# Image-and-text attention encoder followed by a top-feature mixture of experts

A Trainium2 kernel in raw Bass, and a series of changes to it. Each change is traced through the code, then its result is given.

The kernel embeds 16 images with their text, runs attention on each, and passes the 1808 tokens through experts that each keep the top 96 of 192 features, then through a closing MLP. PE fills PSUM banks, ACT drains most of them, DVE ranks features and forms products, Pool normalises and weighs, and SP moves tiles. The list `FIRST` orders 38 attention stages of images 0 to 2, and later stages, gates and expert units are placed on numbered steps, 16 to a block. Each engine runs its own queue, and counted semaphores such as `att_done`, `misc_out`, `att_norm`, `gated` and `gu_out` order them. The counts awaited come from dictionaries such as `NTH`, `MISC_NTH` and `GU_NTH`, built from the same lists.

## The inputs

The reference program's inputs, by name, type and shape:

~~~text
x: float32 [16, 3, 96, 96]
txt: float32 [16, 77, 192]
L0_tok_proj_w: float32 [192, 768]
L0_tok_proj_b: float32 [192]
L0_attn_w_qkv: float32 [192, 576]
L0_attn_b_qkv: float32 [576]
L0_attn_scale: float32 [12]
L0_attn_w_proj: float32 [192, 192]
L0_attn_b_proj: float32 [192]
L0_ffn_posembed: float32 [16, 192]
L0_ffn_pos_w: float32 [192, 192]
L0_ffn_pos_b: float32 [192]
L0_ffn_gate_w: float32 [192, 192]
L0_ffn_gate_b: float32 [192]
L0_ffn_eg_w: float32 [16, 96, 192]
L0_ffn_eu_w: float32 [16, 96, 192]
L0_ffn_ed_w: float32 [16, 192, 192]
L0_ffn_sg_w: float32 [192, 384]
L0_ffn_su_w: float32 [192, 384]
L0_ffn_sd_w: float32 [384, 192]
L0_ffn_ln_g: float32 [192]
L0_ffn_ln_b: float32 [192]
L0_ffn_m1_w: float32 [192, 192]
L0_ffn_m1_b: float32 [192]
L0_ffn_m2_w: float32 [192, 192]
L0_ffn_m2_b: float32 [192]
~~~

## The kernel

This version passes the check below. Parts that the changes do not touch are left out, as marked.

~~~python
from contextlib import ExitStack
import concourse.bass as bass
from concourse import mybir
F32 = mybir.dt.float32
BF16 = mybir.dt.bfloat16
U16 = mybir.dt.uint16
ALU = mybir.AluOpType
ACT = mybir.ActivationFunctionType
AX_X = mybir.AxisListType.X
IMAGES, CHANNELS, SIDE, PATCH = 16, 3, 96, 16
PATCHES = (SIDE // PATCH) ** 2
TEXT = 77
TOK = PATCHES + TEXT
TOKENS = IMAGES * TOK
PDIM = CHANNELS * PATCH * PATCH
PCH = PDIM // 128
D = 192
HALF = D // 2
HEADS, DH = 12, 16
HG = HEADS // 4
EXPERTS = 16
TOP = D // 2
ROUNDS = TOP // 8
SHARED = 2 * D
GRP = 4
BPT = EXPERTS // GRP
COLS = GRP * TOP
TILE = 128
OCT = 16
PER = TILE // OCT
LO, HI = 16, D // 16
TILES = TOKENS // TILE
REST = TOKENS - TILES * TILE
PACK = TILE // REST
BANDS = EXPERTS // PACK
assert REST == OCT and PACK == PER
LOW_P = 32
CODE_K = 2 * PER + 1
REST_UNITS = SHARED // D + BANDS
UNITS = EXPERTS + SHARED // D
NEG = -3.0e38
MASKED = -1.0e30
EPS1, EPS2 = 1e-5, 1e-6
QUADS = TILE // 32
PICKS = 8
TABLE = 16 * PER * 2
LAST = BPT * TILES
AFTER = OCT * (LAST + 1)
MISC_B, XG_B, GU_B, Y_B, CODE_B = 0, 3, 4, 5, 6
LOOK_B = 1, 2
def tile_of(n):
    return (0, 0) if n == 0 else ((n - 1) // BPT + 1, (n - 1) % BPT)
STAGES = ["embed", "turn_x", "q", "k", "v", "s0", "s1", "s2", "t0", "t1", "t2", "mix", "turn_o", "proj", "turn_h"]
GAP = {"turn_x": 4, "t0": 9, "turn_o": 4, "turn_h": 4}
PERIOD = 58
AHEAD = 3
FREE = {None: [0, 2, 4, 6, 8, 10, 12, 14], 0: [1, 5, 7, 9, 11, 13, 15], 1: [1, 5, 7, 13],
        2: [1, 5, 7, 9, 11, 13, 15], 3: [1, 5, 7, 9, 11, 13, 15]}
FIRST = [(0, "embed"), (1, "embed"), (0, "turn_x"), (0, "q"), (0, "k"), (0, "v"), (1, "turn_x"), (0, "s0"), (0, "s1"), (0, "s2"),
         (1, "q"), (0, "t0"), (0, "t1"), (0, "t2"), (0, "mix"), (1, "v"), (0, "turn_o"), (0, "proj"), (1, "k"), (0, "turn_h"),
         (1, "s0"), (1, "s1"), (1, "s2"), (2, "embed"), (1, "t0"), (1, "t1"), (1, "t2"), (2, "turn_x"), (1, "mix"), (2, "q"),
         (1, "turn_o"), (1, "proj"), (2, "k"), (2, "v"), (1, "turn_h"), (2, "s0"), (2, "s1"), (2, "s2")]
FIRST_MORE = {(0, "turn_x"): [(1, "embed")], (0, "s1"): [(0, "s0")], (0, "s2"): [(0, "s1"), (0, "s2")],
              (1, "s1"): [(1, "s0")], (1, "s2"): [(1, "s1"), (1, "s2")], (2, "s2"): [(2, "s0"), (2, "s1"), (2, "s2")]}
REST_OF = ["t0", "t1", "t2", "mix", "turn_o", "proj", "turn_h"]
FIRST_BANKS = [2, XG_B, GU_B, CODE_B, CODE_B + 1, 1]
def attention_steps():
    at, used = {}, set()
    for i in range(AHEAD - 1, IMAGES):
        step = max(at.get((i - 1, "turn_o"), -1) + 1, PERIOD * (i - AHEAD))
        for stage in REST_OF if i < AHEAD else STAGES:
            if stage not in ("embed", "t0") or stage == "t0" and i >= AHEAD:
                step += GAP.get(stage, 2)
            while step in used or step % OCT not in FREE[tile_of(step // OCT)[1] if step >= OCT else None]:
                step += 1
            at[i, stage] = step
            used.add(step)
    return at
ATT_PE = attention_steps()
ORDER = FIRST + sorted(ATT_PE, key=ATT_PE.get)
NTH = {pair: k + 1 for k, pair in enumerate(ORDER)}
ATT_MORE = {}
# ... lines 83 to 87 left out
PE_STAGE = {step: pair for pair, step in ATT_PE.items()}
OUT_STAGE = {step + 1: pair for pair, step in ATT_PE.items()}
MORE_STAGE = {}
for _pair, _step in ATT_MORE.items():
    MORE_STAGE.setdefault(_step, []).append(_pair)
def max_after():
    spots = {(0, 0, 2): 1, (1, 0, 4): 2}
    for i in range(AHEAD, IMAGES):
        rounds = 2 * ROUNDS * (ATT_PE[i, "s2"] + 5 - 8) // OCT + 2 * (2 * ROUNDS)
        block, r = divmod(rounds, 2 * ROUNDS)
        spots[block, r // ROUNDS, r % ROUNDS] = i
    return spots
MAX_AFTER = max_after()
def stored_before(n):
    return [i for i in range(AHEAD - 1, IMAGES) if -(-(ATT_PE[i, "turn_h"] + 1 - 15) // OCT) + 1 == n]
def bank_of(i, stage):
    k = NTH[i, stage] - 1
    return FIRST_BANKS[k % len(FIRST_BANKS)] if k < len(FIRST) else MISC_B
def octet(o):
    return OCT // QUADS * (o % QUADS) + o // QUADS
REST_LIST = [(0, "band", 1), (1, None, 0), (2, None, 1), (3, "band", 0)]
assert len(REST_LIST) == REST_UNITS
def units_of(m):
    first = [(0, None, 0), (1, None, 1)] if m == 0 else []
    return first + [(2 + GRP * m + j, GRP * m + j, None) for j in range(GRP)]
UNIT_SPOTS = {0: [5, 8, 11, 14], 1: [1, 3, 5, 8, 10, 14], 2: [5, 9, 13, 15], 3: [5, 9, 13, 15]}
TAIL_SPOTS = [5, 7, 9, 11]
GATE_SPOTS = {0: {1: (3, 0), 3: (3, 1)}, 1: {}, 2: {3: (0, 0), 7: (0, 1), 11: (1, 0)}, 3: {3: (1, 1), 7: (2, 0), 11: (2, 1)}}
REST_GATES = {3: (2, 0), 7: (2, 1)}
EARLY_SPOTS = {(2, 6): (0, 0), (2, 12): (0, 1), (3, 3): (1, 0), (3, 7): (1, 1), (4, 3): (2, 0), (4, 7): (2, 1)}
TURN = 3
DOWN_LAG = 4
PREPARE = 8
FINAL_PE = {9: 0, 11: 1, 15: 2}
FINAL_ACT = {3: "y", 4: "square", 6: "norm", 10: "zt", 12: "st1", 16: "out"}
FINAL_POOL = {3: 0, 4: 1, 12: 2, 17: 3}
def block_no(t, g):
    return 0 if t == 0 else BPT * (t - 1) + g + 1
def unit_steps():
    at = {}
    for n in range(1, LAST + 2):
        t, g = tile_of(n)
        tm, units = (t if g else t - 1), units_of((g - 1) % BPT)
        if tm == 0:
            units = REST_LIST
        for (u, e, half), spot in zip(units, TAIL_SPOTS if n > LAST else UNIT_SPOTS[g]):
            at[OCT * n + spot] = (tm, u, e, half)
    return at
def gate_steps():
    at = {OCT * 0 + o: (1,) + pair for o, pair in REST_GATES.items()}
    at.update({OCT * n + o: (2,) + pair for (n, o), pair in EARLY_SPOTS.items()})
    for n in range(1, LAST + 1):
        t, g = tile_of(n)
        for o, (b, pair) in GATE_SPOTS[g].items():
            if (g == 0 or t < TILES) and (t > 1 or g == 0):
                at[OCT * n + o] = (t if g == 0 else t + 1, b, pair)
    return at
def final_steps(offsets):
    return {OCT * block_no(t + 1, 1) + o: (t, what) for t in range(TILES + 1) for o, what in offsets.items()}
UNIT_AT = unit_steps()
GATE_AT = gate_steps()
TURN_AT = {OCT * (n + 1) + TURN: n for n in range(LAST + 1)}
LAST_UNITS = [UNIT_AT[AFTER + spot] for spot in TAIL_SPOTS]
LAST_BANKS = [GU_B, CODE_B, CODE_B + 1, LOOK_B[0]]
FINAL_PE_AT, FINAL_ACT_AT, FINAL_POOL_AT = final_steps(FINAL_PE), final_steps(FINAL_ACT), final_steps(FINAL_POOL)
EARLY_GATES = [(0, 0, 0), (1, 0, 0), (1, 0, 1), (1, 1, 0), (1, 1, 1)]
GU_USES = [("gate",) + use for use in EARLY_GATES]
GU_USES += [use for step, use in sorted([(s, ("gate",) + x) for s, x in GATE_AT.items()] +
                                        [(s, ("unit", x[0], x[1])) for s, x in UNIT_AT.items()])]
GU_NTH = {use: k + 1 for k, use in enumerate(GU_USES)}
MISC_USES = [("stage",) + pair for pair in FIRST]
# ... lines 159 to 161 left out
MISC_NTH = {use: k + 1 for k, use in enumerate(MISC_USES)}
# ... lines 163 to 165 left out
def slots(slot):
    slot(0, 0)
    for t in range(1, TILES + 1):
        for g in range(BPT):
            slot(t, g)
def units_before(t):
    return 0 if t == 0 else REST_UNITS + UNITS * (t - 1)
def pairs_before(t, g):
    return 0 if t == 0 else BANDS // 2 + 2 * (BPT * (t - 1) + g)
def experts_of(n):
    return BANDS if n == 0 else GRP
def start(t):
    return 0 if t == 0 else REST + (t - 1) * TILE
def last_image(t):
    return (REST + TILE * t - 1) // TOK
LN = {pair: k + 1 for k, pair in enumerate(p for p in ORDER if p[1] in ("embed", "proj"))}
SCORED = {pair: k + 1 for k, pair in enumerate(p for p in ORDER if p[1] in ("s0", "s1", "s2"))}
def build(nc, patches, txt, w_patch, b_patch, w_qk, scale, w_v, w_o, pos_t, w_pos, w_gate, b_gate, w_shared,
          w_sdown, w_exp, w_down, w_m1, w_m2, cols, ident_in, place_in, code_in, mask_in, out):
    tok_d = nc.dram_tensor("tok_d", [TOKENS, D], F32, kind="Internal").ap()
    norm_d = nc.dram_tensor("norm_d", [TOKENS, D], F32, kind="Internal").ap()
    normt_d = nc.dram_tensor("normt_d", [HALF, 2, TOKENS], F32, kind="Internal").ap()
    rest_d = nc.dram_tensor("rest_d", [TILE, D], F32, kind="Internal").ap()
    digit_d = nc.dram_tensor("digit_d", [2, 2, 2, TILE, COLS], BF16, kind="Internal").ap()
    with ExitStack() as ctx:
        def sb(name, shape, dt=F32):
            return ctx.enter_context(nc.sbuf_tensor(name, shape, dt))
        def sem(name):
            return ctx.enter_context(nc.semaphore(name))
# ... lines 195 to 209 left out
        ps = ctx.enter_context(nc.psum_tensor("ps", [128, 8, 512], F32))
# ... lines 211 to 316 left out
        ZEROED_FIRST, ZEROED, QK_IN, POS_IN, PE_IN, CONSTS, LATE = 7, 7, 32, 32, 32, 16, 16 * 10
        def code_base(n, a):
            return 64 * (n % 2) + LOW_P * a
        def turn_view(i, stage):
            return ps[0:HALF, bank_of(i, stage), 0:256].rearrange("p (k j) -> p k j", k=2)[:, :, 0:TOK]
        def expert_load(t, m):
            return 1 + 2 * (t - 1) + m // 2
        def stage_out(i, stage):
            return MISC_NTH["stage", i, stage]
        def keys_of(t, g, pair):
            return GU_NTH["gate", t, g, pair]
        with nc.Block() as block:
            @block.sync
            def _(sp):
                def load_image(i):
                    if i >= 2:
                        sp.wait_ge(att_done, NTH[i - 2, "embed"])
                    sp.dma_start(patch[:, i % 2], patches[i]).then_inc(patch_in[i % 2], 16)
                    sp.dma_start(text[PATCHES:TOK, i % 2, :], txt[i]).then_inc(text_in[i % 2], 16)
                def store_image(i):
                    at = slice(i * TOK, (i + 1) * TOK)
                    sp.wait_ge(att_norm, LN[i, "proj"])
                    if i == 0:
                        first = hs[0:REST, :]
# ... lines 341 to 345 left out
                    if i == 0:
                        sp.wait_ge(zeroed, ZEROED)
                        build_table(0, 0)
                        build_table(0, 1)
                    sp.wait_ge(misc_out, stage_out(i, "turn_h"))
                    sp.dma_start(normt_d[:, :, at], hst[:]).then_inc(normt_out, 16)
                def load_gate(t):
                    sp.wait_ge(normt_out, 16 * last_image(t) + 16)
                    sp.dma_start(nt_gate[0:HALF, :, :], normt_d[:, :, start(t):start(t) + TILE]).then_inc(nt_gate_in, 16)
                def load_mlp(t):
                    sp.wait_ge(normt_out, 16 * last_image(t) + 16)
                    sp.dma_start(nt_mlp[:], normt_d[:, :, start(t):start(t) + TILE]).then_inc(nt_mlp_in, 16)
                def load_resid(t):
                    sp.wait_ge(tok_out, 16 * last_image(t) + 16)
                    many = REST if t == 0 else TILE
                    sp.dma_start(resid[0:many, :], tok_d[start(t):start(t) + many, :]).then_inc(resid_in, 16)
                def load_experts(first, par, used=0):
                    if used:
                        sp.wait_ge(gate_up, used)
                    sp.dma_start(wexp[:, par], w_exp[:, first:first + GRP, :]).then_inc(weights_in[par], 16)
                    if used:
                        sp.wait_ge(downed, used)
                    sp.dma_start(wdown[:, par], w_down[:, first:first + GRP, :, :]).then_inc(weights_in[par], 16)
# ... lines 369 to 419 left out
                sp.dma_start(patch[:, 0], patches[0]).then_inc(patch_in[0], 16)
                sp.dma_start(wpatch[:], w_patch).then_inc(embed_in, 16)
                sp.dma_start(text[PATCHES:TOK, 0, :], txt[0]).then_inc(text_in[0], 16)
                sp.dma_start(bpatch[:], b_patch).then_inc(embed_in, 16)
                sp.wait_ge(embed_in, 32)
                load_image(1)
                sp.dma_start(mask_f, mask_in.rearrange("p h j -> p (h j)")).then_inc(mask_in_s, 16)
                sp.dma_start(wv[:], w_v).then_inc(v_in, 16)
                sp.dma_start(wo[:], w_o).then_inc(o_in, 16)
                load_image(2)
                sp.dma_start(codef[0:32], code_in[0:32, 0, :]).then_inc(late_in, 16)
                sp.dma_start(codef[32:64], code_in[32:64, 1, :]).then_inc(late_in, 16)
                sp.dma_start(codef[64:96], code_in[0:32, 0, :]).then_inc(late_in, 16)
                sp.dma_start(codef[96:128], code_in[32:64, 1, :]).then_inc(late_in, 16)
                sp.dma_start(placef, place_in).then_inc(late_in, 16)
                sp.dma_start(colv[:], cols[0:HALF, 0:8]).then_inc(late_in, 16)
                sp.dma_start(wm1[:], w_m1).then_inc(late_in, 16)
                sp.dma_start(wm2[:], w_m2).then_inc(late_in, 16)
                sp.dma_start(wshared[:], w_shared).then_inc(late_in, 16)
                sp.dma_start(wsdown[:], w_sdown).then_inc(late_in, 16)
                load_experts(2 * GRP, 0)
                load_experts(3 * GRP, 1)
# ... lines 442 to 447 left out
                slots(slot)
                sp.wait_ge(late_in, LATE)
                sp.wait_ge(fin_ready, TILES + 1)
                sp.dma_start(out[start(TILES):start(TILES) + TILE, :], fin[:]).then_inc(out_last, 16)
                sp.wait_ge(out_done, 16 * TILES)
                sp.wait_ge(out_last, 16)
            @block.vector
            def _(dve):
# ... lines 456 to 461 left out
                nc.vector.memset(kz[:], 0.0).then_inc(zeroed_first, 1)
                nc.vector.memset(nt_packed[HALF:HALF + 1], 1.0).then_inc(zeroed, 1)
                nc.vector.memset(place[:], 0.0).then_inc(zeroed, 1)
                nc.vector.memset(nt_gate[HALF:HALF + 1, :, :], 1.0).then_inc(zeroed, 1)
                nc.vector.memset(st1[HALF:HALF + 1, :, :], 2.0).then_inc(zeroed, 1)
                nc.vector.memset(ps[:, Y_B, 0:D], 0.0).then_inc(zeroed, 1)
                nc.vector.memset(table[:], 0.0).then_inc(zeroed, 1)
                dve.wait_ge(qk_in, QK_IN)
                nc.vector.tensor_tensor(
# ... lines 471 to 475 left out
                nc.vector.tensor_reduce(pstat[:, 0:1], ps[0:EXPERTS, MISC_B, 0:D], AX_X, ALU.max, negate=True).then_inc(pe_max, 1)
                nc.vector.memset(rows[:], 1.0).then_inc(zeroed, 1)
                dve.wait_ge(pe_exp, 1)
                nc.vector.reciprocal(pstat[:, 2:3], pstat[:, 1:2]).then_inc(pe_norm, 1)
                dve.wait_ge(pe_norm, 1)
                nc.vector.tensor_scalar(pe_row, pe_row, pstat[:, 2:3], None, ALU.mult).then_inc(pe_norm, 1)
                def score_max(i):
                    for c in range(HG):
                        dve.wait_ge(misc_out, stage_out(i, f"s{c}"))
                        nc.vector.tensor_reduce(nmax[:, 4 * c:4 * c + 4], score[:, c], AX_X, ALU.max, negate=True).then_inc(att_max, 1)
                def set_gates(experts):
                    for e in experts:
                        for part in range(2):
                            nc.vector.tensor_scalar(wgate[0:HALF, part, e, :], gatew[0:HALF, part, :], pe_col[:, part, e:e + 1],
                                                    None, ALU.mult).then_inc(gates_set, 1)
# ... lines 491 to 493 left out
                set_gates(range(0, EXPERTS // 2))
                dve.wait_ge(misc_out, stage_out(0, "mix"))
                nc.vector.reciprocal(rinv[:], mix[:, :, DH]).then_inc(att_rinv, 1)
                set_gates(range(EXPERTS // 2, EXPERTS))
                LAST_STEP = 2 * (2 * ROUNDS - 1) + 1
                def close_pair(pair):
                    dve.wait_ge(chains[pair], LAST_STEP)
                    dve.sem_clear(chains[pair])
                def close_block(n):
                    many, par = experts_of(n), n % 2
                    last = 1 if many > 2 else 0
                    dve.wait_ge(chains[last], LAST_STEP)
                    if n:
                        dve.wait_ge(plain, n)
                    src = idx[:, par, 0:many].rearrange("p e r -> p (e r)")
                    nc.vector.tensor_scalar(digits[:, 0:many * TOP], src, LO - 1, None, ALU.bitwise_and).then_inc(ranked, 1)
                    dve.sem_clear(chains[last])
                def slot(t, g):
# ... lines 512 to 548 left out
                def low_codes(o):
                    dve.wait_ge(code_done, OCT * LAST + o + 1)
                    if o < 4:
                        dve.wait_ge(picked_ready, OCT * LAST + o - 3)
                    nc.vector.tensor_scalar(code[:, o % 4, 1, :], ps[:, CODE_B + 1, 0:COLS], 0.0, None, ALU.max).then_inc(code_low, 1)
                def pick(o):
                    dve.wait_ge(looked, OCT * LAST + o + 1)
                    if o % QUADS == 0:
                        dve.wait_ge(placed, QUADS * LAST + (o - PICKS) // QUADS + 1)
                    dve.wait_ge(code_low, o + 1)
                    nc.vector.tensor_tensor(picked[:, o % PICKS, :], ps[:, LOOK_B[o % 2], 0:COLS], code[:, o % 4, 1, :],
                                            ALU.mult).then_inc(picked_last, 1)
                def hide_last(j):
# ... lines 562 to 564 left out
                    tanh_of = tanh_s[:, j] if j < 2 else gu_s[:, j - 2, 0]
                    dve.wait_ge(gu_out, GU_NTH["unit", TILES, u])
                    dve.wait_ge(hidden, units_before(TILES) + LAST_UNITS[0][1])
                    for c in range(2):
                        ins = nc.vector.scalar_tensor_tensor(place_of[:, c], tanh_of[:, c], 1.0, gu[:, 0, c], ALU.add, ALU.mult)
# ... lines 570 to 584 left out
                for j in range(len(LAST_UNITS)):
                    hide_last(j)
                dve.wait_ge(tanh_ready, TILES + 1)
                nc.vector.scalar_tensor_tensor(st1[0:HALF], zt[:], 1.0, st1[0:HALF], ALU.add, ALU.mult).then_inc(st1_ready, 1)
                dve.wait_ge(m2_done, TILES + 1)
                dve.wait_ge(resid_in, 16 * TILES + 16)
                dve.wait_ge(out_done, 16 * TILES)
                nc.vector.scalar_tensor_tensor(fin[:], ps[:, MISC_B, 0:D], 0.5, resid[:], ALU.mult, ALU.add).then_inc(fin_ready, 1)
            @block.scalar
            def _(act):
                def attend_out(i, stage):
# ... lines 596 to 600 left out
                    if stage == "turn_x":
                        nc.scalar.activation(xt[0:HALF], turn_view(i, stage), ACT.Copy).then_inc(misc_out, 1)
                    if stage == "q":
                        nc.scalar.activation(qt[:], ps[:, bank, 0:HG * TOK].rearrange("p (c j) -> p c j", c=HG),
                                             ACT.Copy).then_inc(misc_out, 1)
                    if stage == "k":
                        for j in range(4):
# ... lines 608 to 611 left out
                    if stage == "v":
                        nc.scalar.activation(v[:, :, 0:DH], ps[0:TOK, bank, 0:D].rearrange("p (h d) -> p h d", h=HEADS),
                                             ACT.Copy).then_inc(misc_out, 1)
                    if stage[0] == "s":
                        nc.scalar.activation(score[:, int(stage[1])], ps[0:TOK, bank, 0:4 * TOK].rearrange("p (h j) -> p h j", h=4),
                                             ACT.Copy).then_inc(misc_out, 1)
                    if stage in ("t0", "t1", "t2"):
                        c = int(stage[1])
                        nc.scalar.activation(probt[:, 4 * c:4 * c + 4, :], ps[0:TOK, bank, 0:4 * TOK].rearrange("p (h j) -> p h j", h=4),
                                             ACT.Copy).then_inc(misc_out, 1)
                    if stage == "mix":
                        if i:
                            act.wait_ge(att_o, i)
                        nc.scalar.activation(mix[:].rearrange("p h d -> p (h d)"), ps[0:TOK, bank, 0:HEADS * (DH + 1)],
                                             ACT.Copy).then_inc(misc_out, 1)
                    if stage == "turn_o":
                        nc.scalar.activation(ot[0:HALF], turn_view(i, stage), ACT.Copy).then_inc(misc_out, 1)
                    if stage == "proj":
                        if i:
                            act.wait_ge(tok_out, 16 * i)
                        nc.scalar.activation(h2[:], ps[0:TOK, bank, 0:D], ACT.Copy, accum_out=stat[:, 2 * (i % 2) + 1, 0:1]).then_inc(misc_out, 1)
                    if stage == "turn_h":
                        if i:
                            act.wait_ge(normt_out, 16 * i)
                        if i == 1:
                            act.wait_ge(packed, 2)
                        nc.scalar.activation(hst[:], turn_view(i, stage), ACT.Copy).then_inc(misc_out, 1)
                        if i < 2:
                            mine, at = (slice(REST, TOK), 0) if i == 0 else (slice(0, REST + TILE - TOK), TOK - REST)
                            many = mine.stop - mine.start
                            nc.scalar.activation(nt_gate[0:HALF, :, at:at + many], turn_view(i, stage)[:, :, mine],
                                                 ACT.Copy).then_inc(gate_tile, 1)
                def attend_more(i, stage):
                    if stage in ("embed", "proj"):
                        k = 0 if stage == "embed" else 1
                        act.wait_ge(att_mean, LN[i, stage])
                        if k and i:
                            act.wait_ge(norm_out, 16 * i)
                        if k and i == 1:
                            act.wait_ge(rest_out, 16)
                        nc.scalar.activation((hs if k else xn)[:], h2[:] if k else h[:, i % 2, :], ACT.Square, bias=stat[:, 2 * (i % 2) + k, 1:2],
                                             accum_out=stat[:, 2 * (i % 2) + k, 2:3]).then_inc(att_square, 1)
                    if stage[0] == "s":
                        c = int(stage[1])
                        act.wait_ge(att_max, SCORED[i, stage])
                        for j in range(4):
                            ins = nc.scalar.activation(score[:, c][:, j, :], score[:, c][:, j, :], ACT.Exp,
                                                       bias=nmax[:, 4 * c + j:4 * c + j + 1])
                        ins.then_inc(att_exp, 1)
                def keys_out(t, g, pair):
                    bank = MISC_B if (t, g, pair) in EARLY_GATES else GU_B
                    act.wait_ge(gated, pairs_before(t, g) + pair + 1)
                    nc.scalar.activation(keys_rest if t == 0 else keys[:, g, 2 * pair:2 * pair + 2, :],
                                         ps[:, bank, 0:2 * D].rearrange("p (e f) -> p e f", e=2),
                                         ACT.Copy).then_inc(gu_out, 1)
                def turned_out(n):
                    many = experts_of(n)
                    act.wait_ge(x_turned, n + 1)
                    nc.scalar.activation(xwt[:, 0:many], ps[0:TOP, MISC_B, 0:many * TILE].rearrange("p (e j) -> p e j", e=many),
                                         ACT.Copy).then_inc(misc_out, 1)
                def prepare(n):
                    many, par = experts_of(n), n % 2
                    act.wait_ge(ranked, n + 1)
                    if n:
                        act.wait_ge(digits_out, 16 * n)
                    w = many * TOP
                    nc.scalar.activation(dcode[:, 1, 1, 0:w], digits[:, 0:w], ACT.Copy)
                    nc.scalar.activation(whole[:, 0:w], idx[:, par, 0:many].rearrange("p e r -> p (e r)"), ACT.Copy).then_inc(plain, 1)
                    nc.scalar.activation(ntop[:, par, 0:many], vals[:, par, 0:many, 0], ACT.Copy, scale=-1.0).then_inc(negated, 1)
                def exponentials(n, e):
                    par = n % 2
                    if e == 0:
                        act.wait_ge(negated, n + 1)
                        if n >= 2:
                            act.wait_ge(weighted, n - 1)
                    ins = nc.scalar.activation(ew[:, par, e, :], vals[:, par, e, :], ACT.Exp, bias=ntop[:, par, e:e + 1],
                                               accum_out=esum[:, par, e:e + 1])
                    if e == experts_of(n) - 1:
                        ins.then_inc(weights_ready, 1)
                def code_out(n, o):
                    act.wait_ge(code_done, OCT * n + o + 1)
                    if n == LAST:
                        act.wait_ge(looked, OCT * n + o - 3)
                    elif n or o >= 4:
                        act.wait_ge(picked_ready, OCT * n + o - 3)
                    w = experts_of(n) * TOP
                    if n < LAST:
                        nc.scalar.activation(code[:, o % 4, :, 0:w], ps[:, CODE_B:CODE_B + 2, 0:w], ACT.Relu).then_inc(code_ready, 1)
                    else:
                        nc.scalar.activation(code[:, o % 4, 0, :], ps[:, CODE_B, 0:COLS], ACT.Relu).then_inc(code_ready, 1)
                def looked_up(n, o):
                    w = experts_of(n) * TOP
                    act.wait_ge(looked, OCT * n + o + 1)
                    if n or o >= 4:
                        act.wait_ge(picked_ready, OCT * n + o - 3)
                    nc.scalar.activation(looked_s[:, o % 4, 0:w], ps[:, LOOK_B[o % 2], 0:w], ACT.Copy).then_inc(looked_out, 1)
                def step_work(step):
                    n, o = divmod(step, OCT)
# ... lines 710 to 737 left out
                def activate(tm, u, e):
# ... lines 739 to 743 left out
                    if width == TILE:
                        nc.scalar.activation(tanh_s[:, u % 2], gu[:, 0], ACT.Tanh, scale=0.5)
                        nc.scalar.activation(gu_s[:, u % 2], gu, ACT.Copy).then_inc(gu_out, 1)
                    else:
                        nc.scalar.activation(tanh_s[:, u % 2, :, 0:width], gu[:, 0, :, 0:width], ACT.Tanh, scale=0.5)
# ... lines 749 to 751 left out
                def scale_out(n):
                    act.wait_ge(placed, QUADS * n + QUADS)
                    act.wait_ge(inverted, n + 1)
                    if n:
                        act.wait_ge(weighted, n)
                    for e in range(experts_of(n)):
                        ins = nc.scalar.activation(xs[:, e, :], ps[:, XG_B, e * TOP:(e + 1) * TOP], ACT.Copy,
                                                   scale=einv[:, n % 2, e:e + 1])
                    ins.then_inc(scaled, 1)
                def y_taken(t):
                    act.wait_ge(downed, units_before(t + 1))
                    if t:
                        act.wait_ge(yn_ready, t)
                    nc.scalar.activation(y[:], ps[:, Y_B, 0:D], ACT.Copy, scale=0.5, accum_out=st[:, 0:1]).then_inc(y_out, 1)
                def final(t, what):
                    if what == "y":
# ... lines 768 to 771 left out
                    if what == "norm":
                        act.wait_ge(shift_ready, t + 1)
                        nc.scalar.activation(yn[:], y[:], ACT.Identity, scale=st[:, 4:5], bias=st[:, 5:6]).then_inc(yn_ready, 1)
                    if what == "zt":
                        act.wait_ge(y_turned, t + 1)
# ... lines 777 to 779 left out
                        ins.then_inc(misc_out, 1)
                    if what == "st1":
                        act.wait_ge(m1_done, t + 1)
                        for k in range(2):
                            ins = nc.scalar.activation(st1[0:HALF, k, :], ps[0:HALF, MISC_B, k * TILE:(k + 1) * TILE],
                                                       ACT.Identity, bias=colv[:, k:k + 1])
                        ins.then_inc(misc_out, 1)
                        act.wait_ge(misc_out, MISC_NTH["final", t, 1])
                        nc.scalar.activation(zt[:], st1[0:HALF], ACT.Tanh, scale=0.5).then_inc(tanh_ready, 1)
                    if what == "out":
                        act.wait_ge(m2_done, t + 1)
                        if t:
                            act.wait_ge(out_done, 16 * t)
                        nc.scalar.activation(m2s[:], ps[:, MISC_B, 0:D], ACT.Copy, scale=0.5).then_inc(misc_out, 1)
                act.dma_start(ident[:], ident_in).then_inc(consts_in, 16)
                act.wait_ge(embed_in, 32)
                act.dma_start(wqk[:], w_qk).then_inc(qk_in, 16)
                act.dma_start(scl, bass.AP(tensor=scale.tensor, offset=0, ap=[[0, 128], [1, HEADS]])).then_inc(qk_in, 16)
                act.wait_ge(zeroed_first, ZEROED_FIRST)
                for i, stage in FIRST:
                    attend_out(i, stage)
                    if stage in ("embed", "proj") and (i, stage) != (1, "embed"):
                        attend_more(i, stage)
                    if (i, stage) == (0, "embed"):
                        act.wait_ge(consts_in, CONSTS)
                        nc.scalar.activation(identb[:], ident[:], ACT.Copy).then_inc(masked, 1)
                    if (i, stage) == (0, "turn_x"):
                        act.wait_ge(mask_in_s, 16)
                        nc.scalar.activation(maskb[:].rearrange("p h j -> p (h j)"), mask_f, ACT.Copy).then_inc(masked, 1)
                    if (i, stage) == (0, "q"):
                        act.wait_ge(pe_max, 1)
                        nc.scalar.activation(pe_row, ps[0:EXPERTS, MISC_B, 0:D], ACT.Exp, bias=pstat[:, 0:1],
                                             accum_out=pstat[:, 1:2]).then_inc(pe_exp, 1)
                    if (i, stage) == (0, "s2"):
                        act.wait_ge(pe_mm, 2)
                        nc.scalar.activation(pe_col[:], ps[0:HALF, MISC_B, 256:256 + 2 * EXPERTS].rearrange("p (c e) -> p c e", c=2),
                                             ACT.Copy).then_inc(pe_col_ready, 1)
                    if (i, stage) == (0, "turn_h"):
                        keys_out(0, 0, 0)
                    if (i, stage) == (1, "mix"):
                        act.wait_ge(late_in, LATE)
                        nc.scalar.activation(codew[:], codef, ACT.Copy).then_inc(placed_w, 1)
                        for half in (0, 64):
                            act.wait_ge(placed_w, 1 if half == 0 else 3)
                            nc.scalar.activation(codew[half:half + 2 * PER, :], codef[half:half + 2 * PER, :], ACT.Copy,
                                                 scale=1.0 / LO).then_inc(placed_w, 1)
                            act.wait_ge(placed_w, 2 if half == 0 else 4)
                            nc.scalar.activation(codew[half:half + PER, :], codef[half:half + PER, :], ACT.Copy,
                                                 scale=1.0 / LO ** 2).then_inc(placed_w, 1)
                        act.wait_ge(zeroed, ZEROED)
                        for r in range(PER // 2):
                            nc.scalar.activation(place[:, r, PER * r:PER * r + PER],
                                                 placef[:, OCT - 1:OCT - 1 + 128].rearrange("p (j o) -> p j o", o=OCT)[:, :, 0],
                                                 ACT.Copy).then_inc(placed_w, 1)
                    if (i, stage) == (1, "turn_h"):
                        keys_out(1, 0, 0)
                        prepare(0)
                        for e in range(BANDS):
                            exponentials(0, e)
                    if (i, stage) == (2, "s2"):
                        for g, pair in ((0, 1), (1, 0), (1, 1)):
                            keys_out(1, g, pair)
                    for more in FIRST_MORE.get((i, stage), ()):
                        attend_more(*more)
                code_out(0, 0)
                code_out(0, 1)
                slots(slot)
                activate(*UNIT_AT[AFTER - 1][0:3])
                turned_out(LAST)
                act.wait_ge(hidden, units_before(TILES) + LAST_UNITS[0][1])
                for j, (tm, u, e, half) in enumerate(LAST_UNITS):
                    gu = ps[0:HALF, LAST_BANKS[j], :].rearrange("p (a c j) -> p a c j", a=2, c=2)
                    act.wait_ge(gate_up, units_before(tm) + u + 1)
                    nc.scalar.activation(tanh_s[:, j] if j < 2 else gu_s[:, j - 2, 0], gu[:, 0], ACT.Tanh, scale=0.5).then_inc(gu_out, 1)
                for what in ("y", "square", "norm", "zt", "st1"):
                    final(TILES, what)
            @block.gpsimd
            def _(pool):
                def attend(i, stage):
                    if stage in ("embed", "proj"):
# ... lines 860 to 874 left out
                def attend_more(i, stage):
                    if stage in ("embed", "proj"):
                        k = 0 if stage == "embed" else 1
                        x = 2 * (i % 2) + k
                        l = LN[i, stage]
                        pool.wait_ge(att_square, l)
                        nc.gpsimd.tensor_scalar(stat[:, x, 2:3], stat[:, x, 2:3], 1.0 / D, EPS1, ALU.mult, ALU.add).then_inc(att_var, 1)
                        pool.wait_ge(att_var, l)
                        nc.gpsimd.tensor_tensor(stat[:, x, 3:4], stat[:, x, 2:3], powers[0:TOK, 0:1], ALU.pow).then_inc(att_rstd, 1)
                        pool.wait_ge(att_rstd, l)
                        nc.gpsimd.tensor_scalar((hs if k else xn)[:], h2[:] if k else h[:, i % 2, :], stat[:, x, 1:2], stat[:, x, 3:4],
                                                ALU.add, ALU.mult).then_inc(att_norm, 1)
# ... lines 887 to 901 left out
                def pack():
                    pool.wait_ge(misc_out, stage_out(0, "turn_h"))
                    pool.wait_ge(pe_col_ready, 1)
                    for k in range(2):
# ... lines 906 to 911 left out
                def square(n):
                    pool.wait_ge(plain, n + 1)
                    w = slice(0, experts_of(n) * TOP)
                    nc.gpsimd.tensor_tensor(dcode[:, 0, 1, w], whole[:, w], dcode[:, 1, 1, w], ALU.subtract).then_inc(parted, 1)
                    pool.wait_ge(parted, n + 1)
                    nc.gpsimd.tensor_tensor(dcode[:, :, 0, w], dcode[:, :, 1, w], dcode[:, :, 1, w], ALU.mult).then_inc(coded, 1)
                def weigh(n):
                    par, e = n % 2, slice(0, experts_of(n))
                    pool.wait_ge(scaled, n + 1)
                    if n:
                        pool.wait_ge(x_turned, n)
                    nc.gpsimd.tensor_tensor(xw[:, e], xs[:, e], ew[:, par, e], ALU.mult).then_inc(weighted, 1)
                def invert(n):
                    par, many = n % 2, experts_of(n)
                    pool.wait_ge(weights_ready, n + 1)
                    nc.gpsimd.tensor_tensor(einv[:, par, 0:many], esum[:, par, 0:many], powers[:, 4:4 + many], ALU.pow).then_inc(inverted, 1)
# ... lines 928 to 979 left out
                pool.dma_start(powers[:], cols[:, 8:16]).then_inc(powers_in, 16)
                pool.wait_ge(embed_in, 32)
                pool.dma_start(pos_s, pos_t).then_inc(pos_in, 16)
                pool.dma_start(w_pos_s, w_pos).then_inc(pos_in, 16)
# ... lines 984 to 998 left out
            def _(pe):
                def attend(i, stage):
# ... lines 1001 to 1008 left out
                    if stage == "embed":
# ... lines 1010 to 1012 left out
                        if i == 0:
                            pe.wait_ge(embed_in, 32)
                        for ch in range(PCH):
                            nc.tensor.matmul(ps[0:PATCHES, bank, 0:D], patch[:, par, ch, :], wpatch[:, ch, :], start=False, stop=False)
                        nc.tensor.matmul(whole, ones[0:1, 0:TOK], bpatch[:], start=False, stop=True).then_inc(att_done, 1)
                    if stage in ("turn_x", "turn_h", "turn_o"):
                        if stage == "turn_o":
                            pe.wait_ge(att_o, i + 1)
                        else:
                            pe.wait_ge(att_norm, LN[i, "embed" if stage == "turn_x" else "proj"])
                        src = {"turn_x": xn, "turn_h": hs, "turn_o": o_s}[stage]
                        for c in range(2):
# ... lines 1025 to 1027 left out
                    if stage in ("q", "k"):
                        pe.wait_ge(misc_out, stage_out(i, "turn_x"))
                        if (i, stage) == (0, "q"):
                            pe.wait_ge(scaled_q, 1)
# ... lines 1032 to 1037 left out
                    if stage == "v":
                        pe.wait_ge(misc_out, stage_out(i, "turn_x"))
                        if i == 0:
                            pe.wait_ge(v_in, 16)
# ... lines 1042 to 1058 left out
                    if stage == "mix":
                        pe.wait_ge(misc_out, stage_out(i, "t2"))
                        for hd in range(HEADS):
                            ins = nc.tensor.matmul(ps[0:TOK, bank, hd * (DH + 1):(hd + 1) * (DH + 1)], probt[:, hd, :], v[:, hd, :],
                                                   start=True, stop=True)
                        ins.then_inc(att_done, 1)
                    if stage == "proj":
                        pe.wait_ge(misc_out, stage_out(i, "turn_o"))
                        if i == 0:
                            pe.wait_ge(o_in, 16)
# ... lines 1069 to 1084 left out
                def gate_rest():
                    pe.wait_ge(packed, 2)
                    for band in range(BANDS):
                        for k in range(2):
                            ins = nc.tensor.matmul(ps[:, MISC_B, band * D:(band + 1) * D], nt_packed[0:HALF + k, k, band],
                                                   gatew[0:HALF + k, k, :], start=(k == 0), stop=(k == 1))
                    ins.then_inc(gated, 1)
# ... lines 1092 to 1127 left out
                def turn_x(n):
                    pe.wait_ge(misc_out, MISC_NTH["turn", n] - 1)
                    pe.wait_ge(weighted, n + 1)
                    for e in range(experts_of(n)):
                        ins = nc.tensor.transpose(ps[0:TOP, MISC_B, e * TILE:(e + 1) * TILE], xw[:, e, :], ident[:])
                    ins.then_inc(x_turned, 1)
# ... lines 1134 to 1282 left out
def kernel(**inputs):
# ... lines 1284 to 1289 left out
    def halves(w, b=None, rows=None):
        a = np.zeros((rows or HALF + (b is not None), 2, w.shape[1]), f32)
        a[0:HALF, 0], a[0:HALF, 1] = w[0:HALF], w[HALF:D]
        if b is not None:
            a[HALF, 1] = b
        return a
# ... lines 1296 to 1334 left out
    for name, a in arrays.items():
        a = np.ascontiguousarray(a)
        maps[f"in_{name}"] = a
        args[name] = nc.dram_tensor(f"in_{name}", a.shape, _mybir.dt.from_np(a.dtype), kind="ExternalInput").ap()
    out = nc.dram_tensor("out_0", (TOKENS, D), F32, kind="ExternalOutput").ap()
# ... lines 1340 to 1343 left out
~~~

## The check

Each version is built for the chip and then run in the instruction-level simulator with its race detector on. The run must end, and the outputs must be finite and agree with the reference within bounds. A version can fail by a data race (a PSUM bank conflict among them), a semaphore race, a deadlock, NaN or inf, wrong values, a read of memory that it has not written, or a refusal by the build. The simulator fills memory that was never written with NaN and refuses most reads of bytes that still belong to an earlier tile.

## Change 1, to the kernel above

~~~diff
--- before.py
+++ after.py
@@ -58,9 +58,9 @@
         2: [1, 5, 7, 9, 11, 13, 15], 3: [1, 5, 7, 9, 11, 13, 15]}
 FIRST = [(0, "embed"), (1, "embed"), (0, "turn_x"), (0, "q"), (0, "k"), (0, "v"), (1, "turn_x"), (0, "s0"), (0, "s1"), (0, "s2"),
          (1, "q"), (0, "t0"), (0, "t1"), (0, "t2"), (0, "mix"), (1, "v"), (0, "turn_o"), (0, "proj"), (1, "k"), (0, "turn_h"),
-         (1, "s0"), (1, "s1"), (1, "s2"), (2, "embed"), (1, "t0"), (1, "t1"), (1, "t2"), (2, "turn_x"), (1, "mix"), (2, "q"),
-         (1, "turn_o"), (1, "proj"), (2, "k"), (2, "v"), (1, "turn_h"), (2, "s0"), (2, "s1"), (2, "s2")]
-FIRST_MORE = {(0, "turn_x"): [(1, "embed")], (0, "s1"): [(0, "s0")], (0, "s2"): [(0, "s1"), (0, "s2")],
+         (1, "s0"), (1, "s1"), (1, "s2"), (1, "t0"), (1, "t1"), (1, "t2"), (2, "embed"), (1, "mix"), (2, "turn_x"), (1, "turn_o"),
+         (2, "q"), (1, "proj"), (2, "k"), (2, "v"), (1, "turn_h"), (2, "s0"), (2, "s1"), (2, "s2")]
+FIRST_MORE = {(1, "turn_x"): [(1, "embed")], (0, "s1"): [(0, "s0")], (0, "s2"): [(0, "s1"), (0, "s2")],
               (1, "s1"): [(1, "s0")], (1, "s2"): [(1, "s1"), (1, "s2")], (2, "s2"): [(2, "s0"), (2, "s1"), (2, "s2")]}
 REST_OF = ["t0", "t1", "t2", "mix", "turn_o", "proj", "turn_h"]
 FIRST_BANKS = [2, XG_B, GU_B, CODE_B, CODE_B + 1, 1]
~~~

The change moves image 2's `embed`, `turn_x` and `q` later in `FIRST`, and re-keys `attend_more(1, "embed")` in `FIRST_MORE` from `(0, "turn_x")` to `(1, "turn_x")`. Two things are to be checked: whether each moved stage's bank from `FIRST_BANKS` is drained before PE writes it, and whether the `att_square` behind PE's `att_norm` wait for `(1, "turn_x")` is raised before ACT waits on that stage.

`bank_of` takes `FIRST_BANKS[k % len(FIRST_BANKS)]`, with k one less than the stage's position, so a bank belongs to a position. Positions 24 to 31, where the order changes, keep banks 1, 2, 3, 4, 6, 7, 1 and 2. Each was last used six positions earlier, and `for i, stage in FIRST:` drains in list order. These positions are not what decides.

`(1, "turn_x")` is position 7. Before PE reads `xn` for it, PE waits for `att_norm` at `LN[1, "embed"]`, which is 2. The second `att_norm` increment ends Pool's `attend_more(1, "embed")`, which begins with `pool.wait_ge(att_square, l)`, l being 2. ACT has raised `att_square` once, at `(0, "embed")`. Its direct call excludes `(1, "embed")`, so the second Square comes only through `FIRST_MORE`.

ACT's loop body runs `attend_out(i, stage)` first and the `FIRST_MORE` calls last. Under the new key that Square stands behind ACT's wait for PE's seventh stage, and ACT's queue is strict FIFO. ACT waits for PE, PE for Pool's `att_norm`, Pool for ACT's `att_square`: the circle is closed.

Verdict: it deadlocks.

Result: the version deadlocked.

~~~text
DeadlockException: Deadlock detected!
simulate(): machine quiescent with 27 timeline(s) still parked — deadlock:
  core 0 I-15473: parked on SemWait { wait: SyncWait { sync_type: semaphore, id: 128, ant_name: Some("att_done"), wait_mode: sem_ge_imm, wait_value: Some(7), wait_reg: None }, receive_overhead_ns: 8 }
  core 0 I-15475: parked on DeviceAcquire { device: Engine { engine: Activation, component: WAIT_STAGE }, role: OTHER, parts: DeviceParts { mask: 65535, mode: 0 } }
  core 0 I-15477: parked on DeviceAcquire { device: Engine { engine: Activation, component: WAIT_STAGE }, role: OTHER, parts: DeviceParts { mask: 65535, mode: 0 } }
  core 0 I-15479: parked on DeviceAcquire { device: Engine { engine: Activation, component: WAIT_STAGE }, role: OTHER, parts: DeviceParts { mask: 65535, mode: 0 } }
[cut]
~~~

## Change 2, to the kernel above

~~~diff
--- before.py
+++ after.py
@@ -631,16 +631,16 @@
                             act.wait_ge(tok_out, 16 * i)
                         nc.scalar.activation(h2[:], ps[0:TOK, bank, 0:D], ACT.Copy, accum_out=stat[:, 2 * (i % 2) + 1, 0:1]).then_inc(misc_out, 1)
                     if stage == "turn_h":
-                        if i:
-                            act.wait_ge(normt_out, 16 * i)
                         if i == 1:
                             act.wait_ge(packed, 2)
-                        nc.scalar.activation(hst[:], turn_view(i, stage), ACT.Copy).then_inc(misc_out, 1)
                         if i < 2:
                             mine, at = (slice(REST, TOK), 0) if i == 0 else (slice(0, REST + TILE - TOK), TOK - REST)
                             many = mine.stop - mine.start
                             nc.scalar.activation(nt_gate[0:HALF, :, at:at + many], turn_view(i, stage)[:, :, mine],
                                                  ACT.Copy).then_inc(gate_tile, 1)
+                        if i:
+                            act.wait_ge(normt_out, 16 * i)
+                        nc.scalar.activation(hst[:], turn_view(i, stage), ACT.Copy).then_inc(misc_out, 1)
                 def attend_more(i, stage):
                     if stage in ("embed", "proj"):
                         k = 0 if stage == "embed" else 1
@@ -792,7 +792,6 @@
                             act.wait_ge(out_done, 16 * t)
                         nc.scalar.activation(m2s[:], ps[:, MISC_B, 0:D], ACT.Copy, scale=0.5).then_inc(misc_out, 1)
                 act.dma_start(ident[:], ident_in).then_inc(consts_in, 16)
-                act.wait_ge(embed_in, 32)
                 act.dma_start(wqk[:], w_qk).then_inc(qk_in, 16)
                 act.dma_start(scl, bass.AP(tensor=scale.tensor, offset=0, ap=[[0, 128], [1, HEADS]])).then_inc(qk_in, 16)
                 act.wait_ge(zeroed_first, ZEROED_FIRST)
~~~

The change makes ACT's `turn_h` branch fill `nt_gate` before its `normt_out` wait and `hst` copy, and drops the `embed_in` wait ahead of the `wqk` and `scl` loads. Two things are to be checked: whether `hst` is still overwritten only after `packed` and `normt_out` show its readers finished, and whether the `wqk` and `scl` loads touch no bytes whose ordering came from `embed_in`.

ACT's `turn_h` copy writes `hst`. SP reads it in `sp.dma_start(normt_d[:, :, at], hst[:])`, adding 16 to `normt_out` per image, and for image 0 Pool's `pack` is counted by `packed`. Image 1 now takes `act.wait_ge(packed, 2)`, the `nt_gate` copy, the wait for `normt_out` at 16, then the `hst` copy. Both waits still stand ahead of the overwrite. Image 0's copy has no `normt_out` wait, so its `misc_out` lets SP raise that 16. The `nt_gate` copies write columns 0 to 96 and 97 to 127, disjoint from each other and from `hst`.

`embed_in` receives 16 from each of SP's loads of `wpatch` and `bpatch`, so 32 reports those two landings. It never covered PE's reads of them, which recur at every image's `embed`. Had `wqk` or `scl` shared their bytes, the load would have destroyed live weights even behind the wait. The order that `wqk` and `scl` need is `dve.wait_ge(qk_in, QK_IN)`: 32, two loads of 16, untouched here.

Verdict: it passes the check.

Result: the version passed the check.

## Change 3, to the kernel above

~~~diff
--- before.py
+++ after.py
@@ -135,11 +135,10 @@
     return at
 def gate_steps():
     at = {OCT * 0 + o: (1,) + pair for o, pair in REST_GATES.items()}
-    at.update({OCT * n + o: (2,) + pair for (n, o), pair in EARLY_SPOTS.items()})
     for n in range(1, LAST + 1):
         t, g = tile_of(n)
         for o, (b, pair) in GATE_SPOTS[g].items():
-            if (g == 0 or t < TILES) and (t > 1 or g == 0):
+            if g == 0 or t < TILES:
                 at[OCT * n + o] = (t if g == 0 else t + 1, b, pair)
     return at
 def final_steps(offsets):
~~~

The change drops `EARLY_SPOTS` from `gate_steps` and lets `GATE_SPOTS` place tile 2's gates during tile 1, as for later tiles. Two things are to be checked: whether each tile 2 pair reaches `keys` after tile 1's last read of that group and before DVE needs it, and whether `GU_NTH` still matches the order in which PE fills and ACT drains `GU_B`.

The six affected pairs of tile 2 were at steps 38, 44, 51, 55, 67 and 71. `GATE_SPOTS` at blocks 3 and 4 puts them at 51, 55, 59, 67, 71 and 75, in the same order, so `keys_out` still awaits `gated` 10 to 15. Each fill moves later in its queue, hence every wait that protected tile 1's `keys` still precedes it. On the other side, `max_after` reckons DVE at 24 rounds per 16 steps, which opens the ranking of blocks 5, 6 and 7 at steps 56, 72 and 88; their second pairs are filled at 55, 67 and 75. Tile 3's pairs hold the same places 64 steps later in the kernel above, so this order of fills and ranks is one that it already runs.

`GU_USES` sorts gates and units by step. Blocks 3 and 4 have units at offsets 5, 9, 13 and 15 and gates at 3, 7 and 11, so no step holds two. The 19 uses before step 51 make `keys_of(2, 0, 0)` 20; the other pairs get 22, 24, 27, 29 and 31. `GU_NTH` is rebuilt from `GATE_AT` and `UNIT_AT`, so counts and placement agree.

Verdict: it passes the check.

Result: the version passed the check.
